# A change to a kernel

A Trainium2 kernel in raw Bass. Each change is traced through the code before it is run; then its result is given, and at the end why.

## The kernel

This version passes the check below. Parts that the changes do not touch are left out, as marked.

~~~python
import numpy as np
import concourse.bass as bass
import concourse.mybir as mybir
from concourse.alu_op_type import AluOpType as ALU
F32 = mybir.dt.float32
BF16 = mybir.dt.bfloat16
F16 = mybir.dt.float16
I32 = mybir.dt.int32
ACT = mybir.ActivationFunctionType
X = mybir.AxisListType.X
P = 128
B, L, D = 2, 1024, 128
T = B * L
NT = T // P
# ... lines 15 to 21 left out
def words_of(shape, dtype):
    n = int(np.prod(shape[1:]))
    return (n + 1) // 2 if dtype in (BF16, F16) else n
class Arena:
    def __init__(self, nc, words):
        self.t, self.words, self.top = nc.alloc_sbuf_tensor("arena", [P, words], F32), words, 0
    def reset(self):
        self.top = 0
    def take(self, shape, dtype=F32):
        at = self.top
        self.top += words_of(shape, dtype)
        assert self.top <= self.words, (self.top, self.words)
        return self.cut(at, shape, dtype)
    def cut(self, at, shape, dtype=F32):
        ap = self.t[0:shape[0], at:at + words_of(shape, dtype)]
        if dtype != F32:
            ap = ap.bitcast(dtype)
        names = "abcde"[:len(shape) - 1]
        if len(names) > 1:
            ap = ap.rearrange("p (" + " ".join(names) + ") -> p " + " ".join(names), **dict(zip(names, shape[1:])))
        return ap
class Count:
    def __init__(self, nc, name):
        self.sem, self.n = nc.alloc_semaphore(name), 0
    def on(self, instruction, by=1):
        instruction.then_inc(self.sem, by)
        self.n += by
        return self.n
class Core:
    def __init__(self, nc):
        self.nc, self.mem, self.named = nc, {}, {}
        self.pe, self.dve, self.act, self.pool, self.sp = nc.tensor, nc.vector, nc.scalar, nc.gpsimd, nc.sync
        self.own_dve, self.own_act, self.own_pool = (Count(nc, "own_" + n) for n in ("dve", "act", "pool"))
# ... lines 55 to 57 left out
    def sem(self, name):
        if name not in self.named:
            self.named[name] = self.nc.alloc_semaphore(name)
        return self.named[name]
# ... lines 62 to 69 left out
    def keep(self, name, shape, dtype=F32):
        self.mem[name] = self.nc.alloc_sbuf_tensor(name, shape, dtype)
    def sb(self, name, shape, dtype=F32):
        self.mem[name] = self.arena.take(shape, dtype)
        return self.mem[name]
    def load(self, name, source, shape, dtype=F32):
        self.loads.on(self.sp.dma_start(self.sb(name, shape, dtype)[:], source), 16)
def dve_step(c, instruction):
    c.own_dve.on(instruction)
    c.dve.wait_ge(c.own_dve.sem, c.own_dve.n)
def norm_stats(c, x, n):
    dve, own, bn, mv = c.dve, c.own_dve, c.mem["bn"], c.mem["mv"]
    for t in range(n * TPB, (n + 1) * TPB):
        own.on(dve.bn_stats(bn[:, t, :], x[:, t, :]))
    dve.wait_ge(own.sem, own.n)
    for t in range(n * TPB, (n + 1) * TPB):
        own.on(dve.bn_aggr(mv[:, t, :], bn[:, t, :]))
# ... lines 87 to 98 left out
    pe, ps, k, xn, ident = c.pe, c.psum, c.turn, c.mem["xn"], c.mem["ident"]
# ... lines 100 to 106 left out
def norm_act(c, banks, out_at, blocks=range(NB)):
    act, ps, k, rs = c.act, c.psum, c.turn, c.mem["rs"]
# ... lines 109 to 111 left out
    for b in blocks:
        act.wait_ge(c.sem("n_turned"), NB * k + b + 1)
        act.copy(out_at(b), ps[:, banks[b % len(banks)], :]).then_inc(c.sem("n_xnt"), 1)
# ... lines 115 to 118 left out
NE, F = 8, 512
FC = F // P
SLOTS, GATHERED = 4, 8
def tiles_of(top):
    return T * top // P + NE - 1
def width_of(top):
    return (tiles_of(top) + 3) // 4 * 4
def columns_of(top):
    return width_of(top) if top == 2 else NT
def logits_pe(c, name, weights, blocks=range(NB)):
    pe, ps, S = c.pe, c.psum, c.sem
    tokens = c.mem["xnT"][:, 0:T].rearrange("p (t q i) -> p t q i", q=4, i=32)
    for n in blocks:
        pe.wait_ge(S("n_xnt"), NB * c.turn + n + 1)
        for q in range(4):
            mm = pe.matmul(ps[32 * q:32 * q + 32, 2, n * P:(n + 1) * P], weights, tokens[:, n * TPB:(n + 1) * TPB, q, :],
# ... lines 135 to 137 left out
def route_pe(c, name, top):
    pe, ps, s, S = c.pe, c.psum, c.mem, c.sem
    n, TC = columns_of(top), top * NT
    pe.wait_ge(c.own_pool.sem, c.filled)
    pe.wait_ge(S(name + "_earlier"), 1)
    pe.wait_ge(S(name + "_chosen"), 1)
    chosen = s["sel" if top == 2 else "first"]
# ... lines 145 to 160 left out
def choose_dve(c, name, bias, top):
    s, dve, own, ps, S = c.mem, c.dve, c.own_dve, c.psum, c.sem
    n = columns_of(top)
    lanes, tiles_at = ps[:, 4, 0:P], ps[:, 4, P:P + n]
    own.on(dve.tensor_copy(lanes, s["lanes"][:]))
    own.on(dve.tensor_copy(tiles_at, s["tile_index"][:]))
    dve.tensor_copy(s["earlier_b"][:], s["earlier"][:]).then_inc(S(name + "_earlier"), 1)
    dve.tensor_copy(s["values"][:], s["number"][:]).then_inc(S(name + "_values"), 1)
    lo, eq, pick, l1, l2, best = (s[v] for v in ("lo", "eq", "pick", "l1", "l2", "best"))
# ... lines 170 to 185 left out
    if top == 1:
        largest(lo, l1, first).then_inc(S(name + "_chosen"), 1)
        dve.wait_ge(S(name + "_chosen"), 1)
    else:
        dve_step(c, largest(lo[:], l1, first))
        dve_step(c, dve.scalar_tensor_tensor(pick[:], first, -3e38, lo[:], ALU.mult, ALU.add))
        dve_step(c, largest(pick[:], l2, second))
        dve.tensor_tensor(sel, first, second, ALU.add).then_inc(S(name + "_chosen"), 1)
        dve.tensor_tensor(l2[:], l2[:], l1[:], ALU.subtract).then_inc(S(name + "_gap"), 1)
def spots_dve(c, name, top, masks):
    s, dve, own, ps, S = c.mem, c.dve, c.own_dve, c.psum, c.sem
    n, TC = columns_of(top), top * NT
    lanes, tiles_at = ps[:, 4, 0:P], ps[:, 4, P:P + n]
    row, pick2, whole = (s[v] for v in ("row", "pick2", "whole"))
    for k, mask in enumerate(masks):
        own.on(dve.tensor_tensor(pick2[:, k], row[:], mask, ALU.mult))
    dve.wait_ge(own.sem, own.n)
    dve_step(c, dve.tensor_reduce(whole[:, 0], pick2[:], X, ALU.max))
    own.on(dve.tensor_scalar(whole[:, 1], whole[:, 0], 7, None, ALU.logical_shift_right))
# ... lines 205 to 216 left out
    ps = c.psum
    return ps[:, 3, 0:NT * NE].rearrange("p (t e) -> p t e", e=NE), ps[:, 3, NT * NE:(NT + 1) * NE]
def route0_dve(c):
    name, s, dve, own, ps, S = "f0", c.mem, c.dve, c.own_dve, c.psum, c.sem
# ... lines 221 to 223 left out
    before, count = counts_of(c)
# ... lines 225 to 230 left out
    own.on(dve.tensor_tensor(end[:], begin[:], tiles[:], ALU.add))
    dve_step(c, dve.scalar_tensor_tensor(s["row"][:], begin[:].unsqueeze(1).broadcast_to([P, NT, NE]), float(P), before, ALU.mult, ALU.add))
    spots_dve(c, name, 2, (s["first"][:, 0:NT, :], s["second"][:]))
    after, owner, expert = s["after"], s["owner"], s["expert"]
# ... lines 235 to 241 left out
    own.on(dve.tensor_scalar(shift[:], found, 0.0, float(T), ALU.is_lt, ALU.mult))
    own.on(dve.scalar_tensor_tensor(spare[:], found, 0.0, s["spare"][:], ALU.is_equal, ALU.mult))
# ... lines 244 to 248 left out
def route1_dve(c):
    name, s, dve, own, ps, S = "f1", c.mem, c.dve, c.own_dve, c.psum, c.sem
    choose_dve(c, name, None, 1)
    begin, below, begun, first_tile, rank = (s[v] for v in ("begin", "below", "more", "tiles", "rank"))
    before, count = counts_of(c)
# ... lines 254 to 261 left out
    own.on(dve.scalar_tensor_tensor(rank[:], first_tile[:], float(NT - 1), s["order"][:], ALU.min, ALU.subtract))
    dve.wait_ge(S(name + "_found"), 1)
    dve.tensor_scalar(s["source"][:], ps[:, 5, 0:NT], -1.0, 0.0, ALU.add, ALU.max).then_inc(S(name + "_sourced"), 1)
    after, owner, steps, tile, place = (s[v] for v in ("after", "owner", "steps", "tile", "place"))
    dve.wait_ge(own.sem, own.n)
    over = lambda v: v[:].unsqueeze(2).broadcast_to([P, PASSES, NE])
    each = lambda v: v[:].unsqueeze(1).broadcast_to([P, PASSES, NE])
    dve_step(c, dve.tensor_tensor(after[:], over(steps), each(rank), ALU.is_ge))
    dve_step(c, dve.tensor_reduce(owner[:], after[:], X, ALU.add))
    own.on(dve.tensor_scalar(s["expert"][:], owner[:], -1.0, None, ALU.add))
    dve_step(c, dve.scalar_tensor_tensor(tile[:], steps[:], float(NE + 1), owner[:], ALU.add, ALU.subtract))
    dve.tensor_copy(s["tile_no"][:], tile[:]).then_inc(S(name + "_owned"), 1)
    dve_step(c, dve.scalar_tensor_tensor(place[:], tile[:], float(P), s["number"][:, 0:1].broadcast_to([P, PASSES]), ALU.mult, ALU.add))
# ... lines 275 to 277 left out
def route_pool(c, name, top):
    s, pool, S = c.mem, c.pool, c.sem
    n, step, values = columns_of(top), 2 * TPB, s["values"]
    pool.wait_ge(S(name + "_values"), 1)
    for q in range(0, top * NT, step):
# ... lines 283 to 293 left out
def expert_of(c, engine, t):
    return engine.value_load(c.mem["expert"][0:1, bass.ds(t, 1)], min_val=0, max_val=NE - 1)
def merged(ap):
    return ap.rearrange("p a f -> p (a f)")
# ... lines 298 to 302 left out
def experts0_pe(c):
    name, pe, ps, m, S = "f0", c.pe, c.psum, c.mem, c.sem
    n, ident, wdown, w = tiles_of(2), m["ident"], m["e_down"], m["e_w"]
    xs, xt, h = m["e_x"], m["e_xt"], m["e_h"]
# ... lines 307 to 310 left out
    pe.wait_ge(S(name + "_weights"), c.weights)
    def inner(a, half, bank, done):
        for f in range(FC):
            at = slice(half * F + f * P, half * F + (f + 1) * P)
            mm = pe.matmul(ps[:, bank, f * P:(f + 1) * P], w[:, a.pair, at], xt[:, a.pair, :], start=True, stop=True)
# ... lines 316 to 319 left out
    for s in range(n + 2):
# ... lines 321 to 330 left out
        if d.there:
            ed = bass.ds(expert_of(c, pe, d.t), 1)
# ... lines 333 to 335 left out
            for f in range(FC):
                mm = pe.matmul(ps[:, 5 + 2 * d.pair, 0:P], h[:, d.pair, f * P:(f + 1) * P], merged(wdown[:, ed, f * P:(f + 1) * P]),
                               start=f == 0, stop=f == FC - 1)
            mm.then_inc(down, 1)
def experts0_dve(c):
    name, dve, ps, m, S = "f0", c.dve, c.psum, c.mem, c.sem
    n, xt, sg, h, y = tiles_of(2), m["e_xt"], m["e_sg"], m["e_h"], m["e_y"]
# ... lines 343 to 345 left out
    dve.wait_ge(S(name + "_weights"), c.weights)
    for s in range(n + 2):
        x0, u, d = (Lag(s, lag, n) for lag in range(3))
        if x0.there:
            e = expert_of(c, dve, x0.t)
            if x0.t >= 2:
                dve.wait_ge(up, x0.t - 1)
            dve.tensor_copy(m["e_w"][:, x0.pair, 0:F], merged(m["e_up"][:, bass.ds(e, 1), 0:F])).then_inc(picked, 1)
            dve.wait_ge(turned, x0.t + 1)
            dve.tensor_copy(xt[:, x0.pair, :], ps[:, 6, 0:P]).then_inc(copied, 1)
# ... lines 356 to 364 left out
def experts0_act(c):
    name, act, ps, m, S = "f0", c.act, c.psum, c.mem, c.sem
# ... lines 367 to 369 left out
    act.wait_ge(S(name + "_weights"), c.weights)
    for s in range(n + 1):
        x0, u = Lag(s, 0, n), Lag(s, 1, n)
        if x0.there:
            e = expert_of(c, act, x0.t)
            if x0.t >= 2:
                act.wait_ge(again, x0.t - 1)
            act.copy(m["e_w"][:, x0.pair, F:2 * F], merged(m["e_up"][:, bass.ds(e, 1), F:2 * F])).then_inc(picked2, 1)
# ... lines 378 to 380 left out
def experts0_pool(c, src, dst):
    name, pool, m, S = "f0", c.pool, c.mem, c.sem
# ... lines 383 to 388 left out
    def gather(t):
        if t >= GATHERED:
            pool.wait_ge(turned, t - GATHERED + 1)
        index = bass.IndirectOffsetOnAxis(ap=m["source"][:, t:t + 1], axis=0)
        pool.indirect_dma_start(xs[:, t % GATHERED, :], None, src, index).then_inc(landed[t % GATHERED], 16)
    def scatter(d):
        pool.wait_ge(ready, d.t + 1)
        index = bass.IndirectOffsetOnAxis(ap=m["target"][:, d.t:d.t + 1], axis=0)
# ... lines 397 to 413 left out
def tables_sp(c, w, name, top):
    n, at = columns_of(top), TABLES_AT
    c.tables = 0
    def load(mem, source, shape):
        nonlocal at
        c.mem[mem] = c.arena.cut(at, shape)
        at += words_of(shape, F32)
        assert at <= WORDS
# ... lines 422 to 424 left out
    if top == 2:
        load(name + "_rb", w[name + "_rb"].partition_broadcast(P), [P, NE])
    for mem, shape in (("lower", [P, NE * NE]), ("lanes", [P, P]), ("order", [P, NE])):
        load(mem, w[mem].partition_broadcast(P), shape)
    load("tile_index", w["index"][0:n].partition_broadcast(P), [P, n])
    load("number", w[f"number{top}"], [P, top * NT])
    load("earlier", w["earlier"], [P, P])
    if top == 1:
        load("steps", w["steps"].partition_broadcast(P), [P, PASSES])
def sorted_memory(c, top):
    n = columns_of(top)
    for name, shape in (("lo", [P, NT, NE]), ("wide", [P, NT, 32]), ("eq", [P, NT, NE]), ("best", [P, NT]),
                        ("pick", [P, NT, NE]), ("l1", [P, NT]), ("l2", [P, NT]), ("g1", [P, NT]),
                        ("begin", [P, NE]), ("end", [P, NE]), ("below", [P, NE, NE]),
                        ("row", [P, NT, NE]), ("pick2", [P, top, NT, NE]),
                        ("e_h", [P, 2, F])):
        c.sb(name, shape)
    for name, shape in (("first", [P, NT + 1, NE]), ("second", [P, NT, NE]), ("sel", [P, NT + 1, NE]), ("ones", [P, P]),
                        ("earlier_b", [P, P])):
        c.sb(name, shape, BF16)
    for name, shape in (("at_lane", [P, top * NT, P]), ("at_tile", [P, top * NT, n]), ("carry", [P, top * NT, n]),
                        ("values", [P, top * NT])):
# ... lines 447 to 449 left out
    c.sb("source", [P, n], I32)
    c.sb("whole", [P, 2, top, NT], I32)
    c.own_pool.on(c.pool.memset(c.mem["ones"][:], 1.0))
    c.own_pool.on(c.pool.memset(c.mem["sel" if top == 2 else "first"][:, NT:NT + 1, :], 0.0))
    c.filled = c.own_pool.n
def ffn0_memory(c, w):
    n = width_of(2)
    c.load("spare", w["spare"], [P, n])
    c.load("index", w["index"].unsqueeze(0), [1, n])
    sorted_memory(c, 2)
    for name, shape in (("e_w", [P, 2, 2 * F]), ("e_up", [P, NE, 2 * F]), ("after", [1, n, NE]), ("owner", [1, n]), ("e_x", [P, GATHERED, D]), ("e_xt", [P, 2, P]),
                        ("e_sg", [P, 2, F]), ("e_y", [P, SLOTS, D]), ("e_back", [P, 2, NT, D]), ("g", [P, 2, NT]),
                        ("shift", [P, n]), ("to_spare", [P, n]), ("e_down", [P, NE, F])):
        c.sb(name, shape)
    c.sb("signed", [P, n], I32)
    c.sb("target", [P, n], I32)
    c.sb("expert", [1, n], I32)
def xnt_block(c):
    return lambda b: c.mem["xnT"][:, b * BLK:(b + 1) * BLK]
def rows0_sp(c, n):
    at = slice(n * TPB, (n + 1) * TPB)
    c.sp.dma_start(c.rows_x.rearrange("(p t) d -> p t d", p=P)[:, at, :], c.mem["xn"][:, at, :]).then_inc(c.sem("f0_rows"), 16)
def rows1_sp(c, part, blocks):
    at = slice(blocks[0] * TPB, (blocks[-1] + 1) * TPB)
    to = c.pairs.rearrange("(t p) (k d) -> p t k d", p=P, d=D)[:, at, part, :]
    c.sp.dma_start(to, c.mem[("xn", "x")[part]][:, at, :]).then_inc(c.sem("f1_rows"), 16)
def ffn0_sp(c, w):
    c.sp.dma_start(c.mem["e_up"][:], w["f0_up"]).then_inc(c.sem("f0_weights"), 16)
    for n in range(NB):
        c.sp.wait_ge(c.sem("n_row"), NT * c.turn + TPB * (n + 1))
        rows0_sp(c, n)
    c.sp.dma_start(c.mem["e_down"][:], w["f0_down"]).then_inc(c.sem("f0_weights"), 16)
    c.weights, c.rows = 32, 16 * NB
    c.sp.wait_ge(c.sem(f"f0_landed{GATHERED - 1}"), 16)
    attn1_loads(c, w)
    results_sp(c, c.rows_y)
def ffn0_dve(c, x):
    dve, own, S = c.dve, c.own_dve, c.sem
    norm_roots(c, 1e-5)
    for n in range(NB):
        norm_rows(c, x, n)
    dve.wait_ge(S("f0_tables"), c.tables)
    route0_dve(c)
    gates_dve(c, "f0")
    experts0_dve(c)
    back = c.mem["e_back"]
    for n in range(NB):
        at = slice(n * TPB, (n + 1) * TPB)
        for k in (1, 0):
            dve.wait_ge(S("f0_scaled"), 2 * n + 2 - k)
            dve_step(c, dve.tensor_tensor(x[:, at, :], x[:, at, :], back[:, k, at, :], ALU.add))
        norm_stats(c, x, n)
def ffn0_pe(c):
    norm_pe(c, (6, 7))
    c.pe.wait_ge(c.sem("f0_tables"), c.tables)
    logits_pe(c, "f0", c.mem["f0_rw"][:])
    route_pe(c, "f0", 2)
    experts0_pe(c)
def ffn0_act(c):
    norm_act(c, (6, 7), xnt_block(c))
    route_act(c, "f0")
    experts0_act(c)
    back, g = c.mem["e_back"], c.mem["g"]
    c.act.wait_ge(c.sem("f0_gates"), 1)
    for n in range(NB):
        for k in (1, 0):
            c.act.wait_ge(c.sem(f"f0_back{n}{k}"), 16)
            for t in range(n * TPB, (n + 1) * TPB):
                z = c.act.activation(back[:, k, t, :], back[:, k, t, :], ACT.Identity, scale=g[:, k, t:t + 1])
            z.then_inc(c.sem("f0_scaled"), 1)
    table_ahead(c)
def ffn0(c, w, x):
    ffn0_sp(c, w)
    ffn0_dve(c, x)
    ffn0_pe(c)
    ffn0_act(c)
    route_pool(c, "f0", 2)
    experts0_pool(c, c.rows_x, c.rows_y)
    attn1_ahead(c)
PASSES = NT + NE - 1
# ... lines 530 to 536 stand in the diff
POWER_AHEAD = {2: 1, 5: 2, 8: 3, 9: 4}
# ... lines 538 to 543 stand in the diff
                        ("e_down", [P, 1, F]), ("f1_v", [P, NT]), ("f1_r", [P, NT]), ("f1_e", [P, NT]), ("f1_half", [P, 1])):
        c.sb(name, shape)
    c.sb("expert", [P, PASSES], I32)
    c.sb("tile_no", [P, PASSES], I32)
# ... lines 548 to 563 stand in the diff
    last = slice(3 * TPB, NT)
    dve.wait_ge(own.sem, own.n)
    dve.tensor_scalar(m["rs"][:, last], m["mv"][:, last, 1], 1e-5, None, ALU.add).then_inc(S("n_var"), 1)
    dve.wait_ge(S("n_root"), c.turn + 1)
    dve_step(c, dve.reciprocal(m["rs"][:, last], m["rs"][:, last]))
    dve.wait_ge(S("a1_back"), NB)
    norm_rows(c, x, 3)
    dve.wait_ge(S("f1_tables"), c.tables)
    route1_dve(c)
    xs, xt, bn, mv, v, r, e = (m[k] for k in ("e_x", "e_xt", "bn", "mv", "f1_v", "f1_r", "f1_e"))
    mask = m["mask"]
# ... lines 575 to 580 stand in the diff
        if p:
            dve.wait_ge(S("f1_ready"), p)
        dve.wait_ge(S("f1_down"), p + 1)
        y = merged(xs[:, tile, 0:D])
        dve.scalar_tensor_tensor(y, ps[:, 5 + 2 * (p % 2), 0:P], mask[:, p:p + 1], y, ALU.mult, ALU.add).then_inc(S("f1_ready"), 1)
        if p + 1 < PASSES:
            tiles[p + 1] = tile_of_pass(c, dve, p + 1)
    def statistics(k):
        dve.wait_ge(S("f1_ready"), k + NE)
        dve_step(c, dve.bn_stats(bn[:, k, :], xs[:, k, 0:D]))
        own.on(dve.bn_aggr(mv[:, k, :], bn[:, k, :]))
    def variance(g):
        at = slice(*GROUPS[g])
        dve.wait_ge(own.sem, own.n)
        dve.tensor_scalar(v[:, at], mv[:, at, 1], 1e-12, None, ALU.add).then_inc(S("f1_var"), 1)
    def root(g):
        at = slice(*GROUPS[g])
        dve.wait_ge(S("f1_root"), g + 1)
        if g < BY_POWER:
            dve_step(c, dve.scalar_tensor_tensor(e[:, at], v[:, at], -0.5, r[:, at], ALU.mult, ALU.mult))
            dve_step(c, dve.tensor_tensor(e[:, at], e[:, at], r[:, at], ALU.mult))
            dve_step(c, dve.scalar_tensor_tensor(r[:, at], e[:, at], 1.5, r[:, at], ALU.add, ALU.mult))
        else:
            dve_step(c, dve.reciprocal(r[:, at], r[:, at]))
    def apply(k):
        y = xs[:, k, 0:D]
# ... lines 607 to 613 stand in the diff
        for g in range(len(GROUPS)):
            if GROUPS[g][1] + NE - 2 == p:
                variance(g)
        for k in range(len(APPLY_AT)):
            for g in range(BY_POWER):
                if GROUPS[g][0] == k and ROOT_AT[g] == p:
                    root(g)
            if APPLY_AT[k] == p:
                apply(k)
    for g in range(BY_POWER, len(GROUPS)):
        root(g)
        for k in range(*GROUPS[g]):
            apply(k)
def ffn1_act(c):
    m, act, ps, S = c.mem, c.act, c.psum, c.sem
# ... lines 629 to 645 stand in the diff
        for f in range(FC):
            at = slice(f * P, (f + 1) * P)
            z = act.activation(h[:, p % 2, at], ps[:, p % 2, at], ACT.Gelu, bias=w[:, p % W_SLOTS, F + f:F + f + 1])
        z.then_inc(S("f1_acted"), 1)
    table_ahead(c)
    for g in range(BY_POWER, len(GROUPS)):
        at = slice(*GROUPS[g])
        act.wait_ge(S("f1_var"), g + 1)
        act.wait_ge(S("f1_root"), g)
        act.activation(m["f1_r"][:, at], m["f1_v"][:, at], ACT.Sqrt).then_inc(S("f1_root"), 1)
# ... lines 656 to 666 stand in the diff
    pool.wait_ge(c.loads.sem, c.loads.n)
    for k in range(NT + BIAS_LAG):
        if k < NT:
            index = bass.IndirectOffsetOnAxis(ap=m["source"][:, k:k + 1], axis=0)
            pool.indirect_dma_start(xs[:, k, :], None, c.pairs, index).then_inc(S(f"f1_landed{k}"), 16)
        if k >= BIAS_LAG:
            row = xs[:, k - BIAS_LAG, 0:D]
            pool.wait_ge(S("f1_turned"), k - BIAS_LAG + 1)
            pool.tensor_tensor(row, row, m["f1_bo"][:], ALU.add).then_inc(S("f1_based"), 1)
    def power(g):
        at = slice(*GROUPS[g])
        pool.wait_ge(S("f1_var"), g + 1)
        pool.tensor_tensor(m["f1_r"][:, at], m["f1_v"][:, at], m["f1_half"][:].broadcast_to([P, at.stop - at.start]),
                           ALU.pow).then_inc(S("f1_root"), 1)
    power(0)
    for k in range(NT):
        if k in POWER_AHEAD:
            power(POWER_AHEAD[k])
        pool.wait_ge(S("f1_done"), k + 1)
        index = bass.IndirectOffsetOnAxis(ap=m["source"][:, k:k + 1], axis=0)
        pool.indirect_dma_start(out, index, xs[:, k, 0:D], None).then_inc(S("out"), 16)
def ffn1_pe(c):
    pe, ps, m, S = c.pe, c.psum, c.mem, c.sem
    pe.wait_ge(S("f1_tables"), c.tables)
    logits_pe(c, "f1", m["f1_rw"][:], range(3))
    pe.wait_ge(S("n_row"), NT * c.turn + TPB)
    for j in range(TPB):
        mm = pe.transpose(ps[:, 6, j * P:(j + 1) * P], m["xn"][:, 3 * TPB + j, :], m["ident"][:])
    mm.then_inc(S("n_turned"), 1)
    logits_pe(c, "f1", m["f1_rw"][:], range(3, NB))
    route_pe(c, "f1", 1)
    xs, xt, w, h = m["e_x"], m["e_xt"], m["e_w"], m["e_h"]
    pe.wait_ge(S("f1_sourced"), 1)
    def turn(k):
        pe.wait_ge(S(f"f1_landed{k}"), 16)
        if k >= 2:
            pe.wait_ge(S("f1_copied"), k - 1)
        pe.transpose(ps[:, (4, 6)[k % 2], 0:P], xs[:, k, 0:D], m["ident"][:]).then_inc(S("f1_turned"), 1)
    pe.wait_ge(S("f1_owned"), 1)
    tiles = {0: tile_of_pass(c, pe, 0)}
# ... lines 707 to 713 stand in the diff
            mm = pe.matmul(ps[:, p % 2, f * P:(f + 1) * P], w[:, p % W_SLOTS, f * P:(f + 1) * P], merged(xt[:, tile, :]),
                           start=True, stop=True)
        mm.then_inc(S("f1_up"), 1)
        if p + 1 < PASSES:
            tiles[p + 1] = tile_of_pass(c, pe, p + 1)
    def outer(p):
        if p >= 2:
            pe.wait_ge(S("f1_ready"), p - 1)
        pe.wait_ge(S("f1_acted"), p + 1)
        for f in range(FC):
            mm = pe.matmul(ps[:, 5 + 2 * (p % 2), 0:P], h[:, p % 2, f * P:(f + 1) * P], m["e_down"][:, 0, f * P:(f + 1) * P],
                           start=f == 0, stop=f == FC - 1)
        mm.then_inc(S("f1_down"), 1)
    turn(0)
    for s in range(1, PASSES + 2):
        if s > 2:
            for k in range(NT):
                if TURN_AT[k] == s:
                    turn(k)
        if s <= PASSES:
            inner(s - 1)
        if s <= 2:
            turn(s)
        if s == 1:
            pe.wait_ge(S("f1_weights"), c.weights)
        if s >= 2:
            outer(s - 2)
def ffn1(c, w, x, out):
    ffn1_sp(c, w)
    ffn1_dve(c, x)
    ffn1_pe(c)
    ffn1_act(c)
    ffn1_pool(c, x, out)
def ffn1_layout(a, out):
    out["f1_rw"] = np.pad(a["L1_ffn_Wr"].T, ((0, 0), (0, 32 - NE)))
    out["f1_up"] = np.concatenate([a["L1_ffn_W1"].transpose(1, 0, 2), a["L1_ffn_b1"].reshape(NE, FC, P).transpose(2, 0, 1)], axis=2)
    out["f1_down"] = a["L1_ffn_Wo"].reshape(FC, P, D).transpose(1, 0, 2).reshape(P, 1, F)
    out["f1_bo"], out["f1_gamma"], out["f1_beta"] = a["L1_ffn_bo"], a["L1_ffn_gamma"], a["L1_ffn_beta"]
NH, HD = 16, 8
NG = 4
HG = NH // NG
PAIRS = 7
KR = PAIRS * HD
KA = KR + 3
S1B = 64
QH = L // BLK
U = 2 * NTB
G = B * NG
TILES = 2 * U * G
AHEAD = 22
UNITS1 = ((1, 0), (1, 1), (0, 0), (0, 1), (1, 2), (1, 3), (0, 2), (0, 3))
DVE_UNITS = (1, 2)
NORM_BANKS = (3, 4, 5, 6)
FIRST = 3
LATER = (4, 6, 5, 7)
BANKS = ((0, 1), (2, 7), (0, 1), (2, 7), (0, 1), (5, 6), (3, 4), (2, 7))
OUT_UNITS = {G * U - 6: 0, G * U - 4: 1, G * U - 1: 2}
TURNED = (0, 1, 3)
LAST_MAXIMA = (TILES - AHEAD + 1) // 2 + 1
def evictions():
    out = [("rows", 0)]
    for n in range(G * U * HG):
        out.append(("score", n))
        if n % HG == 1 and n // HG % NTB == NTB - 2 and n // HG + 2 < G * U:
            out.append(("rows", (n // HG + 2) // NTB))
    return out
TAKEN = {item: i for i, item in enumerate(evictions())}
FIVE = TAKEN["score", LAST_MAXIMA * HG]
def bank_of(i):
    return i % 3 if i < FIVE else ((5, 6) + tuple((FIVE + k) % 3 for k in range(3)))[(i - FIVE) % 5]
def before_in_bank(i):
    return max((k for k in range(max(0, i - 5), i) if bank_of(k) == bank_of(i)), default=None)
def attn1_memory(c, w):
    c.sb("a1_part", [P, 4, 3, BLK], BF16)
    c.sb("a1_v", [P, NT, D])
    c.sb("a1_q", [P, NG, QH, HG, BLK], BF16)
    c.sb("a1_p", [P, 3 * HG, BLK])
    c.sb("a1_o", [P, B * NG * QH, BLK])
    c.mem["a1_t"] = c.mem["a1_o"][:, 8:16, :].rearrange("p (n k) t -> p n k t", k=2)
    c.sb("a1_mx", [P, 2, HG * 4])
# ... lines 794 to 798 left out
def attn1_ahead(c):
    pool, at = c.pool, AHEAD_AT
    for name, shape, dtype in (("a1_k", [P, NG, HG, L], BF16), ("a1_va", [P, NTB, NH, 32], F32), ("a1_ms", [P, 3, HG * 4], BF16), ("a1_id", [P, P], BF16)):
        c.mem[name] = c.arena.cut(at, shape, dtype)
        at += words_of(shape, dtype)
    two = float(np.frombuffer(np.array([0x3F803F80], np.uint32).tobytes(), np.float32)[0])
    pool_step(c, pool.memset(c.mem["a1_k"][32:64].rearrange("p g h t -> p (g h t)").bitcast(F32), two))
    pool_step(c, pool.memset(c.mem["a1_va"][:], 0.0))
    pool_step(c, pool.memset(c.mem["a1_va"][:, :, :, HD:HD + 1], 1.0))
    pool_step(c, pool.tensor_copy(c.mem["a1_id"][:], c.mem["ident"][:]))
def attn1_loads(c, w):
    at = TABLES_AT - 3076
    c.ahead = Count(c.nc, "ahead")
    for name, shape, whole in (("wq", [D, D], False), ("wqs", [D, D], False), ("wk", [D, D], False), ("wks", [D, D], False),
# ... lines 813 to 815 left out
        c.mem["a1_" + name] = c.arena.cut(at, shape)
        at += words_of(shape, F32)
        c.ahead.on(c.sp.dma_start(c.mem["a1_" + name][:], source.partition_broadcast(P) if whole else source), 16)
    assert at <= TABLES_AT
# ... lines 820 to 823 left out
def attn1_pe(c):
    pe, ps, m, S = c.pe, c.psum, c.mem, c.sem
    xnT, q, kk, va, pt, o = m["xnT"], m["a1_q"], m["a1_k"], m["a1_va"], m["a1_p"], m["a1_o"]
# ... lines 827 to 890 left out
    def values(u, half=None):
        st, qh, kb = u // U, u % U // NTB, u % NTB
        at = slice(0, BLK) if half is None else slice(half * (BLK // 2), (half + 1) * (BLK // 2))
        if half != 1:
            if kb == 0:
                pe.wait_ge(S("a1_va"), st + 1)
# ... lines 897 to 928 left out
    for u in range(G * U):
        beside = tiles_before(u)
        for i, n in enumerate(beside or (None, None)):
# ... lines 932 to 937 left out
            if i == 0 and u % NTB == NTB - 2 and u + 2 < G * U:
# ... lines 939 to 941 left out
    values(G * U - 2)
    values(G * U - 1)
# ... lines 944 to 949 left out
def attn1_dve(c, x):
    dve, own, ps, m, S = c.dve, c.own_dve, c.psum, c.mem, c.sem
# ... lines 952 to 956 left out
    def project(n):
# ... lines 958 to 961 left out
        own.on(dve.scalar_tensor_tensor(t[:, 0, :], ps[:, bank1, :], m["a1_bcol"][:, b1:b1 + 1],
# ... lines 963 to 992 left out
    o, rd, halves, rows = m["a1_o"], m["a1_rd"], G * QH, m["xn"][:].rearrange("p t d -> p (t d)")
    def turn_pair(k):
# ... lines 995 to 1000 left out
        for j in range(QH):
            own.on(dve.transpose(m["a1_ob"][:, j, :], o[:, 2 * k + j, :]))
        dve.wait_ge(own.sem, own.n)
        dve_step(c, dve.reciprocal(sums, ob[:, :, HD]))
        own.on(dve.tensor_tensor(oc[:, :, g * HD:(g + 1) * HD], ob[:, :, 0:HD],
                                 sums.unsqueeze(2).broadcast_to([P, QH * BLK // 32, HD]), ALU.mult))
    def turn(n):
# ... lines 1008 to 1014 left out
        else:
            dve.wait_ge(S("a1_pv"), G * U)
            dve_step(c, dve.transpose(m["a1_ob"][:, k, :], ps[:, 7, :]))
        dve_step(c, dve.reciprocal(rd[:, k, :], ob[:, :, HD]))
        own.on(dve.tensor_tensor(oc[:, :, g * HD:(g + 1) * HD], ob[:, :, 0:HD],
# ... lines 1020 to 1051 left out
def attn1_act(c, x):
    act, ps, m, S = c.act, c.psum, c.mem, c.sem
# ... lines 1054 to 1056 left out
    def leading(n):
# ... lines 1058 to 1062 left out
        act.copy(m["a1_part"][:, n % 4, 0, :], m["a1_t"][:, n % 4, 0, :]).then_inc(S("a1_h0"), 1)
    def following(n):
# ... lines 1065 to 1068 left out
        act.copy(m["a1_part"][:, n % 4, 1, :], m["a1_t"][:, n % 4, 1, :]).then_inc(S("a1_h1"), 1)
# ... lines 1070 to 1080 left out
    def project_v(b):
        act.wait_ge(S("a1_vp"), b + 1)
        act.copy(m["a1_v"][:, b * TPB:(b + 1) * TPB, :], ps[:, 3 + b, :].rearrange("p (t d) -> p t d", d=D)).then_inc(S("a1_v"), 1)
# ... lines 1084 to 1103 left out
    def rows(e):
# ... lines 1105 to 1108 left out
        act.copy(m["a1_mt"][0:3 * HG * 4, :], ps[0:3 * HG * 4, bank_of(i), 0:P]).then_inc(S("a1_exp"), 1)
    rows(0)
    for u in range(G * U):
        for h in range(HG):
# ... lines 1113 to 1117 left out
            if h == 1 and u % NTB == NTB - 2 and u + 2 < G * U:
# ... lines 1119 to 1127 left out
        if u > 1 and u % NTB == 1:
            act.wait_ge(S("a1_pv"), u - 1)
            act.copy(o[:, u // NTB - 1, :], ps[:, 7, :]).then_inc(S("a1_o"), 1)
# ... lines 1131 to 1140 left out
    act.copy(xnt_block(c)(0), ps[:, TURNED[0], :]).then_inc(S("n_xnt"), 1)
    act.wait_ge(S("n_var"), c.turn + 2)
    act.activation(rs[:, last], rs[:, last], ACT.Sqrt).then_inc(S("n_root"), 1)
    for b in (1, 2):
        act.wait_ge(S("n_turned"), NB * (c.turn + 1) + b + 1)
        act.copy(xnt_block(c)(b), ps[:, TURNED[b], :]).then_inc(S("n_xnt"), 1)
def pool_step(c, instruction):
    c.own_pool.on(instruction)
    c.pool.wait_ge(c.own_pool.sem, c.own_pool.n)
def attn1_pool(c, x):
    pool, own, m, S = c.pool, c.own_pool, c.mem, c.sem
    va, v, mx, mn, msp = m["a1_va"], m["a1_v"], m["a1_mx"], m["a1_mn"], m["a1_ms"]
# ... lines 1153 to 1170 left out
    def values(st):
# ... lines 1172 to 1175 left out
        pool.tensor_tensor(va[:, :, k * HG:(k + 1) * HG, 0:HD],
                           v[:, b * NTB:(b + 1) * NTB, at].rearrange("p t (h d) -> p t h d", d=HD),
                           m["a1_bv"][:, at].rearrange("p (h d) -> p h d", d=HD).unsqueeze(1).broadcast_to([P, NTB, HG, HD]),
                           ALU.add).then_inc(S("a1_va"), 1)
        pool.wait_ge(S("a1_va"), st + 1)
# ... lines 1181 to 1210 left out
    for e in range(3, 2 * G):
        split_rows(e)
        if e >= 6 and e % 2 == 0 and e // 2 + 1 < G:
# ... lines 1214 to 1219 left out
def attn1_sp(c):
    nc, sp, m, S = c.nc, c.sp, c.mem, c.sem
# ... lines 1222 to 1227 left out
        elif n in DVE_UNITS:
            sp.wait_ge(S("a1_r2d"), n)
        else:
            sp.wait_ge(S("a1_r2"), 1 if n == 0 else n - 1)
        at = slice(heads[0] * HD, heads[1] * HD)
        to = scr[what].rearrange("h d r t -> (h d) r t")[at, :, b * BLK:(b + 1) * BLK]
        rows = to[:, 3 * third:min(3 * third + 3, PAIRS), :] if what == 0 else to[:, third:PAIRS:3, :]
        part = m["a1_part"][at, n % 4, third, :].unsqueeze(1).broadcast_to([rows.shape[0], rows.shape[1], BLK])
        sp.dma_start(rows, part).then_inc(S(f"{sem}{n}"), 16)
    def store_all(n):
        for third in range(3):
            store(n, third, (0, NH), "a1_st")
    def load(what, base, k, at, to, sem):
        sp.dma_start(to, scr[what][k * HG:(k + 1) * HG, :, :, at].rearrange("h d r t -> (d r) h t")).then_inc(S(sem), 16)
    def load_q(base, k, b, qh, name):
        at = slice(b * L + qh * BLK, b * L + (qh + 1) * BLK)
        load(0, base, k, at, q[base:base + KR, k, qh], name)
    def group(base, g, name):
        k, b = g % NG, g // NG
        load(1, base, k, slice(b * L, (b + 1) * L), kk[base:base + KR, k], name)
        for qh in range(QH):
            load_q(base, k, b, qh, name)
    def max_rows(e):
        g, qh = e // 2, e % 2
        sp.wait_ge(S("a1_exp"), TAKEN["rows", e] + 1)
        sp.dma_start(q[KR:KA, g % NG, qh].rearrange("i h t -> i (h t)"), mt[0:3 * HG * 4, :]).then_inc(S(f"a1_mrow{qh}"), 16)
    block = [slice(b * BLK, (b + 1) * BLK) for b in range(QH)]
    first, others = (0, HG), (HG, NH)
    for n in range(FIRST):
        for third in range(3):
            store(n, third, first, "a1_sf")
            if n == 0 and third < 2:
                store(n, third, others, "a1_st")
    for n in range(FIRST):
        sp.wait_ge(S(f"a1_sf{n}"), 48)
        what, b = UNITS1[n]
        if what == 0:
            load_q(S1B, 0, 0, b, "a1_first")
        else:
            load(1, S1B, 0, block[b], kk[S1B:S1B + KR, 0, :, block[b]], "a1_first")
    store(0, 2, others, "a1_st")
    for n in range(1, FIRST):
        for third in range(3):
            store(n, third, others, "a1_st")
    store_all(3)
    sp.wait_ge(S("a1_st3"), 48)
    load_q(S1B, 0, 0, 1, "a1_second")
    for n in range(FIRST):
        sp.wait_ge(S(f"a1_st{n}"), 48)
    group(0, 0, "a1_two0")
    group(S1B, 1, "a1_one1")
    max_rows(0)
    group(0, 1, "a1_two1")
    group(S1B, 2, "a1_one2")
    store_all(4)
    max_rows(1)
    group(0, 2, "a1_two2")
    store_all(5)
    group(S1B, 3, "a1_one3")
    max_rows(2)
    group(0, 3, "a1_two3")
    store_all(6)
    store_all(7)
    for e in range(3, 2 * G):
        max_rows(e)
        if e == 3:
            for n in range(4, 8):
                sp.wait_ge(S(f"a1_st{n}"), 48)
        if e % 2 == 1 and e // 2 + 3 < G:
            g = e // 2 + 3
            sp.wait_ge(S("a1_s1"), 32 * (g - NG + 1))
            group(S1B, g, f"a1_one{g}")
            sp.wait_ge(S("a1_pv"), U * (g - NG + 1))
            group(0, g, f"a1_two{g}")
    for qh in range(2):
        sp.wait_ge(S(f"a1_mrow{qh}"), 16 * G)
def attn1(c, w, x):
    attn1_sp(c)
    attn1_pe(c)
    attn1_act(c, x)
# ... lines 1308 to 1313 stand in the diff
    c.sp.wait_ge(c.sem("f1_beta"), 3)
    rows1_sp(c, 1, range(3))
def attn1_layout(a, out):
    swap = np.arange(D).reshape(-1, 2)[:, ::-1].reshape(-1)
    for n in ("q", "k"):
        out[f"a1_w{n}"] = a[f"L1_attn_W{n}"].T
        out[f"a1_w{n}s"] = a[f"L1_attn_W{n}"][swap].T
    out["a1_wv"] = a["L1_attn_Wv"].T
    out["a1_wo"] = a["L1_attn_Wo"].T.reshape(NG, HG, HD, D).transpose(1, 0, 2, 3).reshape(D, D)
    bq, bk = a["L1_attn_bq"], a["L1_attn_bk"]
    out["a1_bcol"] = np.stack([bq, bq[swap], bk, bk[swap]], 1)
    out["a1_bv"], out["a1_bo"] = a["L1_attn_bv"], a["L1_attn_bo"]
    f = np.float32
    inv = (f(1.0) / f(10000.0) ** (np.arange(0, HD, 2, dtype=f) / f(HD))).astype(f)
    ang = np.repeat(np.arange(L, dtype=f)[:, None] * inv[None, :], 2, axis=1).T
    sign = np.where(np.arange(HD) % 2 == 0, f(-1), f(1))[:, None]
    out["a1_cos"] = np.tile(np.cos(ang), (NH, 1)).astype(f)
    out["a1_sin"] = np.tile(np.sin(ang) * sign, (NH, 1)).astype(f)
H0, DK = 4, 32
CH = 32
NCH = L // CH
S6 = 6
PAD = 32
GR = NCH // 4
QT, KTOK, AT, TT, VBTOK, KBTOK = range(6)
EYE, WT, QS = 0, 1, 2
W_, SUO = (0, 5), ((1, 2), (3, 4))
ORD = (0, 2, 1, 3)
HID = {0: 6, 2: 7, 1: 0, 3: 5}
SUMS = {0: 6, 2: 7, 1: 1, 3: 2}
LOGIT = 6
WB = (3, 4, 7)
TB = (6, 4, 6, 0)
BRANCH = (5, 1, 2, 3, 4)
NU = len(BRANCH)
MS = (1, 2, 0, 5)
OUT = (6, 3, 4, 7)
BS, BU, BO = (slice(k * CH, (k + 1) * CH) for k in range(3))
FIRS = ((1, 0, 1), (2, 1, 2), (3, 3, 8))
UNITS = ((), (5, 1), (2, 0))
HEADS = [slice(32 * h, 32 * h + 32) for h in range(H0)]
HALF = CH // 2
MAT = HALF * CH + HALF
QUART = HALF // 4
KN, KB = AT, TT
CONV = ((0, 1, 2), (3, 4, 5))
SSUM = (6, 7)
SHARE = (2, 3, 4, 0)
PRODS = (2, 3, 4)
STAT = (1, 0)
def attn0_memory(c, w, x_in):
    sp, x, S = c.sp, c.mem["x"], c.sem
    def first(name, source, shape):
        sp.dma_start(c.sb(name, shape)[:], source).then_inc(S("a0_l_" + name), 16)
    def rows(n):
        sp.dma_start(x[:, n * TPB:(n + 1) * TPB, :], block_of(x_in, n)).then_inc(S(f"x{n}"), 16)
    rows(0)
    rows(1)
    first("a0_w3", w["a0_w3"], [D, 3, D])
    sp.dma_start(c.mem["ident"][:], w["ident"]).then_inc(S("ident"), 16)
    c.mem["ab"] = c.sb("a0_ab", [P, 2, BLK])
    c.mem["a0_taps"] = c.mem["ab"][:, 0, :].rearrange("p (j d) -> p j d", j=4)
    sp.dma_start(c.mem["ab"][:, 0, :], w["a0_taps"].partition_broadcast(P)).then_inc(S("a0_l_a0_taps"), 16)
    rows(2)
    rows(3)
    first("a0_bw", w["a0_bw"], [D, D])
    first("a0_tapc", w["a0_tapc"], [D, 2, 4])
    for n, shape in (("diag", [P, CH]), ("fw", [P, 44]), ("sel", [P, S6, 32]), ("share", [P, P]), ("strict", [P, CH]), ("incl", [P, CH]),
                     ("fw1", [P, 1]), ("w1s", [P, D]), ("w1x", [D, D]), ("w2", [D, 24]), ("b1", [D, 1]), ("ow", [D, D]),
                     ("onorm", [D, 1]), ("heads", [P, P])):
        c.load("a0_" + n, w["a0_" + n], shape)
    c.load("a0_b2", w["a0_b2"].partition_broadcast(P), [P, 24])
    c.load("a0_temp", w["a0_temp"].partition_broadcast(P), [P, H0])
    c.sb("a0_wfir", [P, 44, 32])
    c.sb("a0_eps", [P, 2])
    c.sb("a0_tt", [P, 3, H0])
    c.sb("a0_lo", [P, NT, 24])
    c.sb("a0_m", [P, NT * H0])
    c.sb("a0_zero", [P, P])
    c.sb("a0_one", [P, 1])
    c.sb("a0_warm", [P, 9])
    a, m = c.arena, c.mem
    begin = a.top
    m["v4"] = a.take([P, H0 * B * (PAD + L)]).rearrange("p (g b t) -> p g b t", g=H0, b=B)
# ... lines 1398 to 1401 left out
    btf = a.take([P, 2 * B * MAT])
    m["bt"] = btf[:, 0:T]
    m["asub"], m["asub_d"] = [matrix(btf, b) for b in range(B)], blocks(btf)
    ttf = a.take([P, 2 * B * MAT])
# ... lines 1406 to 1408 left out
    opf = a.take([P, NCH * B * 6 * CH])
    m["op"] = opf.rearrange("p (n b o i) -> p n b o i", b=B, o=6, i=CH)
    m["tmp"] = opf[:, 0:NB * 4 * BLK].rearrange("p (j s t) -> p j s t", j=NB, s=4)
    brf = a.take([P, S6 * T])
# ... lines 1413 to 1419 left out
    m["part"] = a.take([P, NB, BLK])
    m["csum"] = m["part"].rearrange("p (k s) t -> p k s t", k=2)
    m["sq"] = a.take([P, 2, BLK])
# ... lines 1423 to 1426 left out
    m["sbuf"] = a.take([P, 2, B, 3, CH])
    m["st"] = a.take([P, B, CH])
    m["uh"] = a.take([P, B, CH])
    end = a.top
    a.top = begin
    m["stt"] = a.take([P, NB, BLK])
    m["sqb"] = a.take([P, 2, BLK])
    m["fu"] = a.take([P, T])
    m["hg"] = a.take([P, T])
    m["expand"] = a.take([P, S6, D])
    m["fw1row"] = a.take([P, D])
    m["spread"] = a.take([P, S6, D], BF16)
    m["spread0"] = a.take([P, 3, D], BF16)
    m["rest0"] = a.take([P, D])
    m["ident_b"] = a.take([P, P], BF16)
    m["parts"] = a.take([P, NT, 3, 24], BF16)
    m["rest"] = a.take([P, NT, 24])
    m["turned"] = a.take([P, NB, BLK], BF16)
    c.expand, c.fw1row = w["a0_expand"], w["a0_fw1row"]
    assert a.top - begin <= H0 * B * (PAD + L) + 2 * T
    a.top = end
# ... lines 1448 to 1452 left out
    sp, m, S = c.sp, c.mem, c.sem
# ... lines 1454 to 1465 left out
    pool, m, S = c.pool, c.mem, c.sem
# ... lines 1467 to 1522 left out
def attn0_dve(c, x):
    dve, own, ps, m, S = c.dve, c.own_dve, c.psum, c.mem, c.sem
# ... lines 1525 to 1607 left out
    for b in range(B):
        own.on(dve.transpose(op[:, :, b, KTOK, :], op[:, :, b, KN, :]))
    dve.wait_ge(own.sem, own.n)
    for n in range(B * GR):
# ... lines 1612 to 1614 left out
        own.on(dve.tensor_tensor(am[:, b, :, 4 * g:4 * g + 4].rearrange("p i n -> p n i"), prods[:, :, 1, :],
# ... lines 1616 to 1621 left out
    for b in range(B):
        own.on(dve.transpose(op[:, :, b, KBTOK, :], op[:, :, b, KB, :]))
# ... lines 1624 to 1633 left out
    def multiplied(k, shape, first, second):
        rows, columns, depth = shape
        terms = places[k % 3][:, 0:rows * columns * depth].rearrange("p (i j k) -> p i j k", i=rows, j=columns)
        own.on(dve.tensor_tensor(terms, first.broadcast_to([P, rows, columns, depth]), second.broadcast_to([P, rows, columns, depth]), ALU.mult))
# ... lines 1638 to 1646 left out
    def product(terms_of, out_of):
        terms, made, sums = terms_of(0), own.n, []
        for k in range(8):
# ... lines 1650 to 1654 left out
            sums.append(own.on(dve.tensor_reduce(out_of(k % 2, slice(k // 2 * QUART, k // 2 * QUART + QUART)), terms, X, ALU.add)))
            terms, made = following, later
    turned = m["a0_turned"]
    for b in range(B):
        own.on(dve.tensor_copy(turned[:, b], tt[b][:, HALF:CH, HALF:CH].rearrange("p k i -> p i k")))
# ... lines 1660 to 1702 left out
    def weights(e):
# ... lines 1704 to 1721 left out
    weights(0)
# ... lines 1723 to 1739 left out
    for j in range(NB):
        sl, t = block_sl(ORD[j]), tmp[:, j]
        for u, s in enumerate(BRANCH):
# ... lines 1743 to 1745 left out
            if k == 7:
                weights(1)
# ... lines 1748 to 1770 left out
def attn0_act(c):
    act, own, ps, m, S = c.act, c.own_act, c.psum, c.mem, c.sem
# ... lines 1773 to 1777 left out
    def turned_rows(n):
        act.wait_ge(S("n_turned"), n + 1)
        at = n % 2 * BLK
        act.copy(xp[:, n // 2, 3 + at:3 + at + BLK], ps[:, SSUM[n % 2], :]).then_inc(S("n_xnt"), 1)
# ... lines 1782 to 1787 left out
    def convolved(n):
        act.wait_ge(S("a0_conv"), 8 * n + 8)
        own.on(act.activation(raw[1][:, block_sl(n)], csum[:, n % 2, 0, :], ACT.Silu))
# ... lines 1791 to 1796 left out
    def projected(n):
        for s, bank in enumerate(CONV[n % 2][1:]):
            act.wait_ge(S("a0_kv"), 2 * n + s + 1)
            act.copy(z2[:, s, n // 2, 3 + n % 2 * BLK:3 + n % 2 * BLK + BLK], ps[:, bank, :]).then_inc(S("a0_z2"), 1)
    projected(0)
    for n in range(NB):
# ... lines 1803 to 1806 left out
        own.on(act.activation(raw[0][:, block_sl(n)], ps[:, bq, :], ACT.Silu))
# ... lines 1808 to 1812 left out
    def filtered(n, i):
        act.wait_ge(S("a0_firm"), n * 3 + i + 1)
        act.copy(br[:, FIRS[i][0], block_sl(n)], ps[:, fir_bank(n, i), :]).then_inc(S("a0_fir"), 1)
    filtered(0, 0)
    for b in range(B):
        act.wait_ge(S("a0_ss"), 2 * b + 2)
        own.on(act.activation(ps[:, SSUM[b], :], ps[:, SSUM[b], :], ACT.Ln, bias=m["a0_eps"][:, 0:1]))
# ... lines 1820 to 1836 left out
    def all_sums(n):
        act.wait_ge(S("a0_stat"), 5 * n + 5)
        act.copy(m["part"][:, n, :], ps[:, STAT[n % 2], :]).then_inc(S("a0_part"), 1)
# ... lines 1840 to 1864 left out
    def begin_chunk(n):
        if n >= 2:
            act.wait_ge(S("a0_u"), (n - 1) * B)
        act.copy(sbuf[:, n % 2, :, QS, :], op[:, n, :, QT, :])
# ... lines 1869 to 1877 left out
    def weight_rows(j):
        act.wait_ge(S("a0_turned"), j + 1)
        act.copy(m["turned"][0:72, j, :], ps[0:72, TB[j], :]).then_inc(S("a0_rows"), 1)
    def warm(k, function):
        act.activation(m["a0_warm"][:, k:k + 1], m["a0_one"][:], function)
    def beside(n):
# ... lines 1884 to 1894 left out
        if n == 20:
            act.wait_ge(S("a0_stat"), 21)
            act.copy(stt[:, 0, :], ps[:, SUMS[0], :]).then_inc(S("a0_hc"), 1)
        if n == 21:
            act.wait_ge(S("a0_stat"), 22)
            act.copy(stt[:, 2, :], ps[:, SUMS[2], :]).then_inc(S("a0_hc"), 1)
# ... lines 1901 to 1969 left out
    def logged(j):
        act.wait_ge(S("a0_ms"), j + 1)
        own.on(act.activation(ps[:, MS[j], :], ps[:, MS[j], :], ACT.Ln, bias=m["a0_eps"][:, 1:2], scale=1.0 / DK))
# ... lines 1973 to 1993 left out
    pe, ps, m, S = c.pe, c.psum, c.mem, c.sem
# ... lines 1995 to 2322 left out
def layout(inputs):
# ... lines 2324 to 2334 left out
    out["steps"] = np.arange(PASSES, dtype=np.float32) - NE
# ... lines 2336 to 2339 left out
    out["f0_down"] = a["L0_ffn_down_w"].transpose(0, 2, 1).reshape(NE, FC, P, D).transpose(2, 0, 1, 3).reshape(P, NE, F)
# ... lines 2341 to 2347 left out
def common_memory(c, w):
    for n, shape in (("x", [P, NT, D]), ("xn", [P, NT, D]), ("xnT", [P, T + 8]), ("bn", [P, NT, 6]),
                     ("mv", [P, NT, 2]), ("rs", [P, NT]), ("ident", [P, P]), ("aside", [P, 4])):
        c.keep(n, shape)
    c.arena = Arena(c.nc, WORDS)
    c.arena.words = TABLES_AT
# ... lines 2354 to 2359 left out
def program(nc, w, x_in, out):
# ... lines 2361 to 2367 left out
    c.arena.reset()
    c.arena.words = AHEAD_AT
# ... lines 2370 to 2374 left out
    c.arena.reset()
# ... lines 2376 to 2380 left out
    c.arena.reset()
# ... lines 2382 to 2402 left out
~~~

## The check

Each version is built for the chip and then run in the instruction-level simulator with its race detector on. The run must end, and the outputs must be finite and agree with the reference within bounds. A version can fail by a data race, a semaphore race, a deadlock, NaN or inf, wrong values, a read of memory that it has not written, or a refusal by the build. The simulator fills memory that was never written with NaN and refuses most reads of bytes that still belong to an earlier tile. The race detector takes semaphore waits and drains, with what follows from them, as order. Queue order serves between TensorE's matmuls and transposes, except in the row-tile case below; on another engine it does not order a compute instruction's write after an earlier compute instruction's read, whatever the distance. It also counts as data races, when nothing orders them, two engines on one PSUM bank and 32-partition quadrant, reads included; two matmuls from different row tiles of one tiling mode into one bank and quadrant; and two Pool instructions in which different Q7 cores both read or both write the same 16 partitions, the cores being counted from each operand's start partition. A wait on an engine's compute instruction covers its earlier compute instructions. Most reads of SBUF or PSUM bytes last written under another tensor's name are refused, padding included.

## Change 1, to the kernel above

~~~diff
--- before.py
+++ after.py
@@ -530,7 +530,8 @@
 TURN_AT = (0, 1, 2, 3, 3, 4, 5, 5, 6, 7, 8, 8, 9, 10, 10, 11)
 GROUPS = ((0, 3), (3, 6), (6, 9), (9, 11), (11, 13), (13, 15), (15, 16))
 BY_POWER = 5
-W_SLOTS = 4
+W_SLOTS = 3
+UP_AT = 2 * D
 BIAS_LAG = 4
 ROOT_AT = (10, 13, 16, 19, 21)
 APPLY_AT = (10, 11, 12, 13, 14, 15, 16, 17, 18, 19, 20, 21, 21)
@@ -538,6 +539,8 @@
 def ffn1_memory(c, w):
     c.load("f1_bo", w["f1_bo"].partition_broadcast(P), [P, D])
     c.load("f1_gamma", w["f1_gamma"].partition_broadcast(P), [P, D])
+    assert c.arena.top == UP_AT
+    c.arena.top += words_of(c.mem["e_up"].shape, F32)
     sorted_memory(c, 1)
     for name, shape in (("e_w", [P, W_SLOTS, F + FC]), ("rank", [P, NE]), ("after", [P, PASSES, NE]), ("owner", [P, PASSES]), ("tile", [P, PASSES]),
                         ("place", [P, PASSES]), ("mask", [P, PASSES]), ("e_x", [P, NT, 2 * D]), ("e_xt", [P, NT, P]),
@@ -548,16 +551,8 @@
 def tile_of_pass(c, engine, p):
     return engine.value_load(c.mem["tile_no"][0:1, bass.ds(p, 1)], min_val=0, max_val=NT - 1)
 def ffn1_sp(c, w):
-    S = c.sem
-    c.sp.dma_start(c.mem["e_down"][:], w["f1_down"]).then_inc(S("f1_weights"), 16)
-    c.weights = 16
-    c.sp.dma_start(c.mem["e_w"][:, 0, :], w["f1_up"][:, 0, :]).then_inc(S("f1_picked0"), 16)
-    c.sp.wait_ge(S("f1_owned"), 1)
-    for p in range(1, PASSES):
-        e = expert_of(c, c.sp, p)
-        if p >= W_SLOTS:
-            c.sp.wait_ge(S("f1_acted"), p - W_SLOTS + 1)
-        c.sp.dma_start(c.mem["e_w"][:, p % W_SLOTS, :], merged(w["f1_up"][:, bass.ds(e, 1), :])).then_inc(S(f"f1_picked{p % W_SLOTS}"), 16)
+    c.sp.dma_start(c.mem["e_down"][:], w["f1_down"]).then_inc(c.sem("f1_weights"), 16)
+    c.weights = 32
     c.sp.wait_ge(c.sem("out"), 16 * NT)
 def ffn1_dve(c, x):
     m, dve, own, ps, S = c.mem, c.dve, c.own_dve, c.psum, c.sem
@@ -575,6 +570,9 @@
     dve.wait_ge(c.loads.sem, c.loads.n)
     dve.wait_ge(S("f1_owned"), 1)
     tiles = {0: tile_of_pass(c, dve, 0)}
+    def take(k):
+        dve.wait_ge(S("f1_turned"), k + 1)
+        dve.tensor_copy(xt[:, k, :], ps[:, (4, 6)[k % 2], 0:P]).then_inc(S("f1_copied"), 1)
     def gain(p):
         tile = bass.ds(tiles[p], 1)
         dve.wait_ge(S("f1_based"), min(p, NT - 1) + 1)
@@ -607,7 +605,12 @@
         dve_step(c, dve.scalar_tensor_tensor(y, y, mv[:, k, 0:1], m["f1_gamma"][:], ALU.subtract, ALU.mult))
         dve.scalar_tensor_tensor(y, y, r[:, k:k + 1], xs[:, k, D:2 * D], ALU.mult, ALU.add).then_inc(S("f1_done"), 1)
     dve.wait_ge(own.sem, own.n)
+    for k in range(3):
+        take(k)
     for p in range(PASSES):
+        for k in range(3, NT):
+            if TURN_AT[k] == p + 2 or p == 0 and TURN_AT[k] <= 2:
+                take(k)
         gain(p)
         if p >= NE - 1:
             statistics(p - NE + 1)
@@ -629,17 +632,22 @@
     w, h, rs = m["e_w"], m["e_h"], m["rs"]
     act.wait_ge(S("n_turned"), NB * (c.turn + 1))
     act.copy(xnt_block(c)(3), ps[:, 6, :]).then_inc(S("n_xnt"), 1)
-    xt = m["e_xt"]
-    def take(k):
-        act.wait_ge(S("f1_turned"), k + 1)
-        act.copy(xt[:, k, :], ps[:, (4, 6)[k % 2], 0:P]).then_inc(S("f1_copied"), 1)
-    take(0)
+    act.wait_ge(S("f1_weights"), c.weights)
+    experts = {0: 0}
+    def pick(p):
+        if p >= W_SLOTS:
+            act.wait_ge(S("f1_up"), p - W_SLOTS + 1)
+            act.wait_ge(S("f1_acted"), p - W_SLOTS + 1)
+        act.copy(w[:, p % W_SLOTS, :], merged(m["e_up"][:, bass.ds(experts[p], 1), :])).then_inc(S("f1_picked"), 1)
+        if p == 0:
+            act.wait_ge(S("f1_owned"), 1)
+        if p + 1 < PASSES:
+            experts[p + 1] = expert_of(c, act, p + 1)
+    pick(0)
+    pick(1)
     for p in range(PASSES):
-        if p < 2:
-            take(p + 1)
-        for k in range(NT):
-            if p >= 2 and TURN_AT[k] == p + 1:
-                take(k)
+        if p + 2 < PASSES:
+            pick(p + 2)
         act.wait_ge(S("f1_up"), p + 1)
         if p >= 2:
             act.wait_ge(S("f1_down"), p - 1)
@@ -656,11 +664,11 @@
 def ffn1_pool(c, x, out):
     pool, m, S = c.pool, c.mem, c.sem
     xs = m["e_x"]
-    c.own_pool.on(pool.memset(m["f1_half"][:], -0.5))
-    c.filled = c.own_pool.n
     at = slice(3 * TPB, NT)
     pool.wait_ge(S("n_row"), NT * c.turn + TPB)
     pool.tensor_tensor(x[:, at, :], x[:, at, :], m["late"][:].unsqueeze(1).broadcast_to([P, TPB, D]), ALU.add).then_inc(S("f1_beta"), 1)
+    c.own_pool.on(pool.memset(m["f1_half"][:], -0.5))
+    c.filled = c.own_pool.n
     route_pool(c, "f1", 1)
     pool.wait_ge(S("f1_rows"), c.rows)
     pool.wait_ge(S("f1_sourced"), 1)
@@ -707,7 +715,7 @@
     def inner(p):
         tile = bass.ds(tiles[p], 1)
         pe.wait_ge(S("f1_copied"), min(p, NT - 1) + 1)
-        pe.wait_ge(S(f"f1_picked{p % W_SLOTS}"), 16 * (p // W_SLOTS + 1))
+        pe.wait_ge(S("f1_picked"), p + 1)
         if p >= 2:
             pe.wait_ge(S("f1_acted"), p - 1)
         for f in range(FC):
@@ -1308,6 +1316,9 @@
     attn1_dve(c, x)
     attn1_pool(c, x)
     tables_sp(c, w, "f1", 1)
+    c.mem["e_up"] = c.arena.cut(UP_AT, [P, NE, F + FC])
+    c.sp.wait_ge(c.sem("a1_va"), G)
+    c.sp.dma_start(c.mem["e_up"][:], w["f1_up"]).then_inc(c.sem("f1_weights"), 16)
     c.sp.dma_start(c.mem["late"][:], w["f1_beta"].partition_broadcast(P)).then_inc(c.sem("late"), 16)
     c.sp.wait_ge(c.sem("a1_nrow"), 3 * TPB)
     rows1_sp(c, 0, range(3))
~~~

### Trace

1. Hunks in order.
- Constants: `W_SLOTS` 4 to 3, new `UP_AT = 2 * D` = 256.
- `ffn1_memory`: reserves `e_up` in the arena, so every later ffn1 buffer moves up.
- `ffn1_sp`: the per-pass weight DMAs go; `e_down` remains; `c.weights` becomes 32.
- `ffn1_dve`: gains `take` (PSUM banks 4 and 6 to `e_xt`, `f1_copied`).
- `ffn1_act`: loses `take` and gains `pick` (`e_up` to `e_w`, `f1_picked`).
- `ffn1_pool`: the `f1_half` memset moves after the `n_row` wait.
- `inner`: waits on `f1_picked` at `p + 1`.
- `attn1`: cuts `e_up` at 256, waits `a1_va` >= G, loads it.

2. Shapes and space. `f1_up` concatenates [128, 8, 512] with [128, 8, 4], giving [P, NE, 516], which matches `e_up`. Its size is 8*516 = 4128 words, so it covers 256..4384. The assert sees `f1_bo` and `f1_gamma`, 128 words each, so top is 256 after a reset. ffn1 then needs roughly 17 to 18.5 thousand words; attn1's first five takes alone are 3072 + 2048 + 8192 + 6144 + 8192 = 27648. Space is no threat.

3. Does the early load trample attn1? `a1_part` is words 0..3072 and `a1_v` 3072..5120, so both are hit. `a1_part` is read by the `store` DMAs. SP waits `a1_sf0..2` at 48, `a1_st0..2` at 48, `a1_st3` at 48, and at `e == 3` `a1_st4..7` at 48. Each counts three DMAs of 16, so every store has landed before SP reaches the new line. `a1_v` is read by Pool's `values(st)`, one `a1_va` increment each. PE waits `st + 1` up to 8, and G is 8, so `a1_va` >= 8 means all eight reads are done. Printed lines show no other reader.

4. Can that wait hang SP? `values(7)` needs PE progress, which rests on group loads that SP issued earlier in `attn1_sp`. What follows (`late`, the row stores) serves later work. No cycle appears.

5. Moved buffers against attn1's last readers: the Pool memsets in `sorted_memory`. `first` starts at 4384 + 2320 = 6704 and its pad is 6768..6772; `ones` is 6904..6968. `a1_q` is 5120..13312 with 2048 words per group, so both lie in group slot 0, `qh` 1. That slot's last user is g = 4, units 64..79. Pool has by then gone through `split_rows(15)`, whose input is the last row maxima, which DVE takes from scores that PE makes near unit 117 (`LAST_MAXIMA` = 118). The skill's TensorE page says matmuls complete in program order, so the g = 4 reads precede. The waits inside `split_rows` are left out; what it splits are those maxima.

6. `f1_half` and `e_down`. With the `at_*` family at 2 bytes, `e_down` is about 16344..16856 and `f1_half` just past 16856, both in `a1_p` (13312..19456), in the slot a rotation by three would give unit 127. The last `values(G*U-1)` reads it. `f1_half` now follows `pool.wait_ge(S("n_row"), NT * c.turn + TPB)`, which needs block 3's rows, after `a1_back`, so after that matmul. `c.filled` in `route_pe` is taken while building PE, before `ffn1_pool` is traced, so its value is the one from `sorted_memory`, as before.

7. Is the `e_down` DMA ordered as well? The last printed waits ahead of it are `a1_nrow` >= 12 and `f1_beta` >= 3, which concern blocks 0 to 2 only. Block 2's output is issued at unit 127 inside the loop, ahead of `values(126)` and `values(127)`, so these waits alone would not close it. However, block 3's rows must also reach `pairs` through `rows1_sp` on SP before the gathers, and `ffn1_sp`, printed whole, ends with a wait on `out` and holds no such store. Those stores therefore sit on SP ahead of `ffn1_sp`, in left-out lines, and must wait for block 3's `xn`. The DMA then follows `a1_back` and the last `values`. The deciding line is unseen, but the dataflow requires it.

8. `pick`. `experts[0]` is 0, as the old slot-0 load assumed. ACT waits `f1_weights` >= 32, the full sum of two DMAs, so both have landed. `pick(0)` writes slot 0, waits `f1_owned`, loads expert 1. `expert` is written before a `dve_step` that precedes `f1_owned`. `pick(1)` fills slot 1; trip p = 0 picks 2. Trip p = 1 picks 3 into slot 0 after `f1_up` >= 1 and `f1_acted` >= 1: PE's reads and ACT's bias reads of pass 0 are done. Trip p = 20 picks 22 into slot 1 after 20 and 20, covering pass 19. The bias read of a slot written by the same engine needs more than queue order; it comes through `f1_picked`, PE, then `act.wait_ge(S("f1_up"), p + 1)`.

9. `take` on DVE: could the loops lock? DVE takes 0, 1, 2 first. PE runs turn(0), inner(0) (copied 1, picked 1), turn(1), inner(1) (copied 2, picked 2), turn(2) (copied 1), outer(0). ACT reaches acted 1 after `pick(2)`, which waits for nothing on DVE past `f1_owned`. DVE p = 0 gets `f1_down` 1.

At p = 1 it takes 3 and 4 (`TURN_AT` 3); PE at s = 3 needs copied 2 and 3, present. At s = 5 turn(7) needs copied 6, that is take(5), done at DVE p = 2, which needs turn(5) from s = 4 and `f1_down` 2 from s = 3. At s = 6 turn(8) needs copied 7, take(6) at p = 3, needing `f1_down` 3 from s = 4. The last, k = 15, turns at s = 11 and is taken at p = 9. All sixteen are covered; the `p == 0` clause adds none. `gain(p)` waits for Pool's `f1_based`, which needs `f1_turned` `p + 1`; turn(p) is at s <= p from p = 3, already passed.

10. Banks. turn(k) waits `f1_copied` >= k - 1, so the copy of k - 2 out of the same bank is complete and PE never writes bank 4 or 6 while DVE reads it. Bank 6's older ACT read is behind `n_xnt`, which PE's logits wait for. DVE's route use of bank 4 comes before `f1_sourced`. `e_xt` gives each k its own slot, so there is no reuse.

11. `e_w` and `e_xt` writes land where `a1_q` and `a1_p` stood. ACT writes after `n_turned` for block 3 and DVE after `f1_turned`, both PE increments beyond attention. PSUM reads by DVE and SBUF copies by ACT with a register offset are legal, as in `experts0_act`.

12. Weighing: slots, counts and the PE–DVE–ACT loop all close. The riskiest new access is the `e_up` load over `a1_part` and `a1_v`, closed by `c.sp.wait_ge(c.sem("a1_va"), G)` and the `a1_st` waits. The residual doubt is a race of the relocated `e_down` DMA with the last reads of `a1_p`, which rests on unseen SP stores. The forecast is a pass.

Verdict before the run: it passes the check (chance of passing: 79 in 100).

### Result

The version passed the check.

## Why change 1 passed

A near version failed with a data race:

~~~text
RaceCondition: Single-core race (core 0)
WRITE(arena) without proper synchronization with prior op READ(arena) which is PE instruction #4400, but this WRITE is only synchronized with PE instructions through #4392.
Prior Instruction I-11591 :  PE Matmult out=[dt.float32@psum_set+396800:[[4096, 32], [1, 512]]] in=[dt.float32@arena_set+16896:[[46192, 128], [1, 512]], dt.float32@arena_set+42476:[[46192, 128], [1, 32]]] start_tensor_calc=False stop_tensor_calc=True tile_size=(128, 32) tile_position=(0, 96)  update:S[a1_pv]++1
Current Instruction I-16099 :  PL Memset out=[dt.float32@arena_set+16920:[[46192, 128], [1, 1]]] mode=Const constant=3204448256  update:S[own_pool]++1
~~~

From that version to this one:

~~~diff
--- before.py
+++ after.py
@@ -665,9 +665,9 @@
     pool, m, S = c.pool, c.mem, c.sem
     xs = m["e_x"]
-    c.own_pool.on(pool.memset(m["f1_half"][:], -0.5))
-    c.filled = c.own_pool.n
     at = slice(3 * TPB, NT)
     pool.wait_ge(S("n_row"), NT * c.turn + TPB)
     pool.tensor_tensor(x[:, at, :], x[:, at, :], m["late"][:].unsqueeze(1).broadcast_to([P, TPB, D]), ALU.add).then_inc(S("f1_beta"), 1)
+    c.own_pool.on(pool.memset(m["f1_half"][:], -0.5))
+    c.filled = c.own_pool.n
     route_pool(c, "f1", 1)
     pool.wait_ge(S("f1_rows"), c.rows)
~~~

The easiest break is `pool.memset(m["f1_half"][:], -0.5)`. The reservation of `e_up` (8·516 = 4128 words), less one `e_w` slot (516), moves `f1_half` up by 3612 words.

The near version differs only in running that memset before `pool.wait_ge(S("n_row"), NT * c.turn + TPB)`. Its message puts the memset at word 16920, inside the moving operand 16896 to 17408 of Matmult I-11591. That is the last quarter of the `a1_p` slot (15360 to 17408), which a rotation by three gives unit 127. Pool was ordered only through PE #4392; the matmul is #4400.

Placed after the wait, the memset follows block 3's `norm_rows(c, x, 3)`, hence `dve.wait_ge(S("a1_back"), NB)`, hence the last attention matmuls. The increments of `n_row` and `a1_back` are themselves in left-out lines.

In the kernel before change 1 the early memset sat at 16920 − 3612 = 13308, in `a1_q` (5120 to 13312), whose last readers are probably score matmuls, in left-out lines; likely Pool's earlier waits, partly left out, covered them.

The deciding rule comes from the message and the check: a write needs a semaphore path from an earlier read on another engine.

On a chip. No chip run of this version is shown, and a pass in the simulator leaves that open.

The trace in hindsight. The forecast was right. Step 6 decided it: it placed `f1_half` in `a1_p`, named the last `values(G*U-1)` as reader and the `n_row` wait as the order. The message fixes the word at 16920 where the step had only "just past 16856". Steps 5 and 7 rested on left-out lines: the waits in `split_rows`, and the block 3 row stores that precede the `e_down` DMA. Step 10's word on the route's use of bank 4 also rests on them. The pass settles these doubts for the simulator's detector, the `e_down` race of step 7 included; it does not show which unseen lines give the order.

To carry over. When a new reservation shifts later arena buffers, recompute each buffer's words against the previous phase's last readers. Check that the first write to each, small memsets included, follows a wait covering those reads.
